# A change to a kernel

A Trainium2 kernel in Tile. Each change is traced through the code before it is run; then its result is given, and at the end why.

## The inputs

From the reference program:

~~~python
kernel_name = 'mk_conv_attn_hybrid_d4_conv_nhwc128_369ff0'
~~~

The reference program's inputs, by name, type and shape:

~~~text
x: float32 [4, 64, 64, 128]
L0_conv_w_in: float32 [128, 512]
L0_conv_conv_w: float32 [3, 3, 1, 256]
L0_conv_conv_b: float32 [256]
L0_conv_w_xproj: float32 [256, 40]
L0_conv_w_dt: float32 [8, 256]
L0_conv_b_dt: float32 [256]
L0_conv_A_log: float32 [256, 16]
L0_conv_D_param: float32 [256]
L0_conv_ln_w: float32 [256]
L0_conv_ln_b: float32 [256]
L0_conv_w_out: float32 [256, 128]
L1_conv_Wf: float32 [128, 128]
L1_conv_bf: float32 [128]
L1_conv_Wi: float32 [128, 128]
L1_conv_bi: float32 [128]
L1_conv_Wd: float32 [128, 128]
L1_conv_bd: float32 [128]
L1_conv_A_real: float32 [64, 7, 7]
L1_conv_A_imag: float32 [64, 7, 7]
L1_conv_B_real: float32 [64, 7, 7]
L1_conv_B_imag: float32 [64, 7, 7]
L2_attn_rotation_params: float32 [16384]
L2_attn_entangle_params: float32 [16384]
L2_attn_Wq: float32 [128, 128]
L2_attn_Wk: float32 [128, 128]
L2_attn_Wv: float32 [128, 128]
L2_ffn_gate_w: float32 [64, 128]
L2_ffn_gate_b: float32 [64]
L2_ffn_weight1: float32 [64, 129, 512]
L2_ffn_weight2: float32 [64, 513, 128]
L3_attn_w_down: float32 [16, 128]
L3_attn_b_down: float32 [16]
L3_attn_in_proj_w: float32 [48, 16]
L3_attn_in_proj_b: float32 [48]
L3_attn_out_proj_w: float32 [16, 16]
L3_attn_out_proj_b: float32 [16]
L3_attn_w_up: float32 [128, 16]
L3_attn_b_up: float32 [128]
L3_attn_gate: float32 [1]
L3_attn_ln_gamma: float32 [128]
L3_attn_ln_beta: float32 [128]
L3_ffn_router_w: float32 [128, 8]
L3_ffn_router_b: float32 [8]
L3_ffn_expert_w: float32 [8, 128, 128]
L3_ffn_expert_b: float32 [8, 128]
~~~

## The kernel

This version passes the check below. Parts that the changes do not touch are left out, as marked.

~~~python
from contextlib import ExitStack
import concourse.bass as bass
from concourse import mybir
from concourse.masks import make_identity
F32 = mybir.dt.float32
U32 = mybir.dt.uint32
AF = mybir.ActivationFunctionType
ALU = mybir.AluOpType
AX = mybir.AxisListType
PSUM = bass.MemoryType.PSUM
DRAM = bass.MemoryType.DRAM
P = 128
B = 4
HW = 64
S = HW * HW
NT = S // P
D = 128
BLK = 512
NBLK = S // BLK
DI = 256
NST = 16
RANK = 8
TC = 64
NCHUNK = S // TC
NH0 = NST // 2
QC = 4
CG = 32
PADW = HW + 2
C = 64
KS = 7
STEPS = 16
UT = 8
E2 = 64
H2 = 512
EG = 4
DK = 16
NH = 4
HD = 4
WIN = 144
STRIDE = 72
HALF = 72
NW = (S - WIN) // STRIDE + 1
COVER = (NW - 1) * STRIDE + WIN
GW = 3
E3 = 8
def tl(pool, shape, tag, dtype=F32, bufs=None):
    return pool.tile(shape, dtype, name=tag, tag=tag, bufs=bufs)
class Common:
    def __init__(self, ctx, tc, cst):
        self.tc, self.nc = tc, tc.nc
        nc = tc.nc
        pool = ctx.enter_context(tc.tile_pool(name="common", bufs=1))
        self.pool = pool
        self.ident = tl(pool, [P, P], "ident")
        make_identity(nc, self.ident)
        self.gmat = tl(pool, [P, P], "gmat")
        nc.sync.dma_start(self.gmat, cst["gmat"])
        self.ones = tl(pool, [P, P], "ones")
        nc.vector.memset(self.ones, 1.0)
        self.eps5 = tl(pool, [P, 1], "eps5")
        nc.vector.memset(self.eps5, 1e-5)
        self.tiny = tl(pool, [P, 1], "tiny")
        nc.vector.memset(self.tiny, 1e-8)
    def rsqrt(self, out, var, tmp):
        nc = self.nc
        nc.scalar.activation(tmp, var, AF.Sqrt, bias=self.eps5[:, 0:1])
        nc.vector.reciprocal(out, tmp)
    def load_transposed(self, dst, src, pool, pp, tag, cols=P):
        nc = self.nc
        rows = src.shape[0]
        w = tl(pool, [P, P], "lt_in")
        nc.sync.dma_start(w[0:rows, 0:cols], src)
        ps = tl(pp, [P, BLK], tag)
        nc.tensor.transpose(ps[0:cols, 0:rows], w[0:rows, 0:cols], self.ident[0:rows, 0:rows])
        nc.vector.tensor_copy(dst, ps[0:cols, 0:rows])
    def transpose4(self, dst, src, pp, tag, act):
        nc = self.nc
        ps = tl(pp, [P, BLK], tag)
        for i in range(4):
            nc.tensor.transpose(ps[:, i * P : (i + 1) * P], src[:, i, :], self.ident)
        if act:
            nc.scalar.copy(dst, ps)
        else:
            nc.vector.tensor_copy(dst, ps)
    def group_norm(self, xT, stats, pool, pp, tag):
# ... lines 86 to 117 left out
            )
def softplus(nc, out, x, u, w):
    nc.scalar.activation(u, u, AF.Exp, scale=-1.0)
    nc.vector.tensor_scalar(w, u, 1.0, None, ALU.add)
    nc.vector.scalar_tensor_tensor(u, w, 1.0, u, ALU.subtract, ALU.subtract)
    nc.scalar.activation(w, w, AF.Ln)
    nc.vector.scalar_tensor_tensor(out, x, 0.0, u, ALU.max, ALU.subtract)
    nc.vector.tensor_tensor(out, out, w, ALU.add)
def layer0(cm, x, W, x1, also, kept):
    tc, nc = cm.tc, cm.nc
    wl = kept.enter_context(tc.tile_pool(name="l0k", bufs=1))
    dr = kept.enter_context(tc.tile_pool(name="l0dram", bufs=2, space=DRAM))
    with ExitStack() as ctx:
        ctx.enter_context(nc.allow_non_contiguous_dma(reason="parameters laid over partitions"))
        wp = ctx.enter_context(tc.tile_pool(name="l0w", bufs=1))
        big = ctx.enter_context(tc.tile_pool(name="l0big", bufs=3))
        tmp = ctx.enter_context(tc.tile_pool(name="l0t", bufs=10))
        t4 = ctx.enter_context(tc.tile_pool(name="l0t4", bufs=4))
        yb = ctx.enter_context(tc.tile_pool(name="l0y", bufs=2))
        p2 = ctx.enter_context(tc.tile_pool(name="l0p2", bufs=2))
        db = ctx.enter_context(tc.tile_pool(name="l0db", bufs=3, space=PSUM))
        pp = ctx.enter_context(tc.tile_pool(name="l0pp", bufs=1, space=PSUM))
        w_in = tl(wp, [P, 4 * P], "w_in")
        nc.sync.dma_start(w_in, W["w_in"])
        w_xp = tl(wp, [P, 2, RANK + 2 * NST], "w_xp")
        nc.sync.dma_start(w_xp, W["w_xproj"].rearrange("(h p) o -> p h o", p=P))
        w_dt = tl(wp, [RANK, DI], "w_dt")
        nc.sync.dma_start(w_dt, W["w_dt"])
        w_out = tl(wl, [P, 2, D], "w_out")
        nc.sync.dma_start(w_out, W["w_out"].rearrange("(h p) o -> p h o", p=P))
        vec = tl(wl, [P, 5, 2], "vec")
        for i, name in enumerate(("conv_b", "b_dt", "D_param", "ln_w", "ln_b")):
            nc.sync.dma_start(vec[:, i, :], W[name].rearrange("(h p) -> p h", p=P))
        A = tl(wp, [P, 2, 2, NH0], "A")
        for p in range(2):
            nc.sync.dma_start(
                A[p * TC : (p + 1) * TC].rearrange("p h g n -> p (h g) n"),
                W["A_log"][:, p * NH0 : (p + 1) * NH0].rearrange("(g d) n -> d g n", d=TC),
            )
        nc.scalar.activation(A, A, AF.Exp)
        nc.vector.tensor_scalar(A, A, -1.0, None, ALU.mult)
        d4 = tl(wp, [P, 2], "d4")
        nc.vector.tensor_scalar(d4, vec[:, 2, :], 4.0, None, ALU.mult)
        avg = tl(wl, [P, P], "avg")
        nc.vector.memset(avg, 1.0 / DI)
        mask = tl(wp, [P, TC], "mask")
        nc.vector.tensor_copy(mask[0:TC, :], cm.ident[0:TC, 0:TC])
        nc.vector.tensor_copy(mask[TC:P, :], cm.ident[TC:P, TC:P][:, ::-1])
        flip = tl(wp, [P, P], "flip")
        nc.vector.memset(flip, 0.0)
        for p in range(2):
            half = slice(p * TC, (p + 1) * TC)
            nc.vector.tensor_copy(flip[half, half], cm.ident[half, half][:, ::-1])
        both = tl(wp, [P, TC], "both")
        nc.vector.tensor_copy(both[0:TC, :], cm.ident[0:TC, 0:TC])
        nc.vector.tensor_copy(both[TC:P, :], cm.ident[TC:P, TC:P])
        cdiag = tl(wp, [3 * CG, 8, 3, CG], "cdiag")
        three = tl(wp, [3 * CG, CG], "three")
        cw = tl(wp, [3 * CG, 3, 8], "cw")
        for dy in range(3):
            rows = slice(dy * CG, (dy + 1) * CG)
            nc.vector.tensor_copy(three[rows], cm.ident[rows, rows])
            for dx in range(3):
                nc.sync.dma_start(
                    cw[rows, dx, :], W["conv_w"][dy, dx, 0].rearrange("(g p) -> p g", p=CG)
                )
        for g in range(8):
            for dx in range(3):
                nc.scalar.activation(
                    cdiag[:, g, dx, :], three, AF.Copy, scale=cw[:, dx, g : g + 1]
                )
        dA = []
        for i in range(2):
            t = tl(wp, [P, QC, 2, NH0, TC], f"dA{i}")
            for c in range(QC):
                nc.vector.memset(t[:, c, :, :, 0:1], 0.0)
            dA.append(t)
        yp = tl(pp, [P, 2, 2, TC], "yp")
        BT = tl(wp, [P, NCHUNK, NST], "BT")
        xc_d = tl(dr, [8, CG, PADW * PADW + 2], "xc_d", bufs=1)
        padded = []
        for i in range(2):
            t = tl(wp, [P, 8, PADW], f"padded{i}")
            nc.vector.memset(t, 0.0)
            padded.append(t)
        for h in range(2):
            frame = xc_d[4 * h : 4 * h + 4].rearrange("g p s -> (g p) s")
            line = padded[h].rearrange("p r w -> p (r w)")
            nc.sync.dma_start(frame[:, 0:PADW], line[:, 0:PADW])
            nc.sync.dma_start(frame[:, (PADW - 1) * PADW :], line[:, 0 : PADW + 2])
        dg_d = tl(dr, [NCHUNK, P, NST * TC], "dg_d", bufs=1)
        img = {}
        def begin(b):
            img[b] = {
                "zs": tl(dr, [P, 2, S], "zs"),
                "dl": tl(dr, [2, P, S], "dl_d"),
                "ct": tl(dr, [NCHUNK, NST, TC], "ct_d"),
                "xT": tl(dr, [2, S, P], "xT_d"),
                "dT": tl(dr, [2, NCHUNK, 2, TC, P], "dT_d"),
                "y0": tl(dr, [P, 2, S], "y0_d"),
                "yr": tl(dr, [P, 2, S], "yr_d"),
            }
        def tokens(b, k, pool=tmp):
            xb = tl(pool, [P, 4, D], "t2k")
            nc.sync.dma_start(
                xb, x[b, k * BLK : (k + 1) * BLK, :].rearrange("(t p) c -> p t c", p=P)
            )
            return xb
        def turned(ps, src):
            for i in range(4):
                nc.tensor.transpose(ps[:, i * P : (i + 1) * P], src[:, i, :], cm.ident)
        def front(b, bank):
            begin(b)
            stats = tl(p2, [P, NBLK, 6], "gn_st", bufs=1)
            xb = tokens(b, 0)
            for k in range(NBLK):
                ps = bank()
                turned(ps, xb)
                nc.vector.bn_stats(stats[:, k, :], ps)
                xb = tokens(b, (k + 1) % NBLK)
                yield
            mv = tl(p2, [P, 2], "gn_mv", bufs=1)
            nc.vector.bn_aggr(mv, stats)
            yield
            pm = bank()
            nc.tensor.matmul(pm[:, 0:1], lhsT=cm.gmat, rhs=mv[:, 0:1], start=True, stop=True)
            gm = tl(p2, [P, 4], "gn_s", bufs=1)
            nc.vector.tensor_copy(gm[:, 0:1], pm[:, 0:1])
            dv = tl(p2, [P, 2], "gn_d", bufs=1)
            nc.vector.tensor_tensor(dv[:, 0:1], mv[:, 0:1], gm[:, 0:1], ALU.subtract)
            nc.vector.scalar_tensor_tensor(
                dv[:, 1:2], dv[:, 0:1], dv[:, 0:1], mv[:, 1:2], ALU.mult, ALU.add
            )
            yield
            pv = bank()
            nc.tensor.matmul(pv[:, 0:1], lhsT=cm.gmat, rhs=dv[:, 1:2], start=True, stop=True)
# ... lines 254 to 259 left out
            for k in range(NBLK):
                cols = slice(k * BLK, (k + 1) * BLK)
                ps = bank()
                turned(ps, xb)
# ... lines 264 to 270 left out
                for i in (2, 3, 0, 1):
# ... lines 272 to 275 left out
                    if i > 1:
                        t = tl(tmp, [P, BLK], "t2k")
                        nc.scalar.activation(t, ps, AF.Silu)
                        nc.sync.dma_start(img[b]["zs"][:, i - 2, cols], t)
                    else:
                        nc.scalar.copy(
                            padded[i][:, :, 1 : HW + 1], ps.rearrange("p (r w) -> p r w", w=HW)
# ... lines 283 to 289 left out
        def shifted(i, pool, tag):
            k, h = divmod(i, 2)
            x3 = [tl(pool, [3 * CG, 2, 8 * PADW], tag) for _ in range(2)]
            for dy in range(3):
                s0 = (8 * k + dy) * PADW
                for i in range(2):
                    nc.sync.dma_start(
                        x3[i][dy * CG : (dy + 1) * CG],
                        xc_d[4 * h + 2 * i : 4 * h + 2 * i + 2, :, s0 : s0 + 8 * PADW]
                        .rearrange("g p s -> p g s"),
                    )
            return x3
        def middle(b, bank, pool, tag, ahead):
            ready = [shifted(i, pool, tag) for i in range(ahead)]
            for k in range(NBLK):
                cols = slice(k * BLK, (k + 1) * BLK)
                xa = []
                for h in range(2):
# ... lines 308 to 328 left out
                    for i in range(4):
                        nc.tensor.transpose(
                            ps[:, i * P : (i + 1) * P], xa[h][:, i * P : (i + 1) * P], cm.ident
                        )
                    t = tl(tmp, [P, 4, P], "t2k")
# ... lines 334 to 338 left out
                ps = bank()
                n = RANK + 2 * NST
                for h in range(2):
                    nc.tensor.matmul(
# ... lines 343 to 350 left out
                nc.sync.dma_start(
                    img[b]["ct"][8 * k : 8 * k + 8].rearrange("c n t -> n c t"),
                    xd[RANK + NST : n, :].rearrange("n (c t) -> n c t", t=TC),
                )
                yield
                ps = bank()
                pb = ps[:, 0 : 8 * NST].rearrange("p (c n) -> p c n", n=NST)
                for c in range(8):
                    for j in range(2):
                        nc.tensor.matmul(
                            pb[j * TC : (j + 1) * TC, c, :],
                            lhsT=xr[0:n, c, :] if j else xd[0:n, c * TC : (c + 1) * TC],
                            rhs=cm.ident[0:n, RANK : RANK + NST], start=True, stop=True,
                        )
                nc.vector.tensor_copy(BT[:, 8 * k : 8 * k + 8, :], pb)
# ... lines 366 to 391 left out
                for h in range(2):
                    t = None
                    for j in range(2):
                        ps = bank()
                        if j == 0:
                            for i in range(4):
                                nc.tensor.transpose(
                                    ps[:, i * P : (i + 1) * P], rs[h][:, i * P : (i + 1) * P],
                                    cm.ident,
                                )
                        else:
                            nc.tensor.matmul(
                                ps, lhsT=flip, rhs=t.rearrange("p t c -> p (t c)"),
# ... lines 405 to 414 left out
        def back(b, bank, tmp=tmp, t4=t4):
            def fetched(k, *names):
                ts = [tl(t4, [P, 2, BLK], "t4k") for _ in names]
                for t, name in zip(ts, names):
                    nc.sync.dma_start(t, img[b][name][:, :, k * BLK : (k + 1) * BLK])
                return ts
            (y0,) = fetched(0, "y0")
            yield
            for k in range(NBLK):
                cols = slice(k * BLK, (k + 1) * BLK)
                xr = tokens(b, k, tmp)
                y, zl = fetched(k, "yr", "zs")
# ... lines 427 to 475 left out
        def place(I):
            u, c = divmod(I, NCHUNK)
            return divmod(u, 2) + (c,)
        def views(t, c):
            return (
                t[:, c * TC : (c + 1) * TC],
                t[:, c::TC],
                t[:, S - (c + 1) * TC : S - c * TC],
                t[:, TC - 1 - c :: TC],
            )
        def load(q):
            b, h, c = place(q * QC)
            cols = slice(c * TC, (c + QC) * TC)
            dp = tl(p2, [P, 2, QC, TC], "dp")
            for p in range(2):
                nc.sync.dma_start(
                    dp[p * TC : (p + 1) * TC].rearrange("p g c t -> p g (c t)"),
                    img[b]["dl"][h, :, cols].rearrange("(g d) t -> d g t", d=TC),
                )
            return {"dp": dp, "dA": dA[q % 2], "h": h}
        def begun(w):
            h, dp = w["h"], w["dp"]
            a0 = tl(p2, [P, QC, 2, NH0], "a0")
            for g in range(2):
                nc.gpsimd.tensor_tensor(
                    a0[:, :, g, :], A[:, h, g, :].unsqueeze(1).to_broadcast([P, QC, NH0]),
                    dp[:, g, :, 0:1].to_broadcast([P, QC, NH0]), ALU.mult,
                )
            w["a0"] = a0
        def decay(w, part):
            for gn in range(4 * part, 4 * part + 4):
                g, n = divmod(gn, NH0)
                nc.scalar.activation(
                    w["dA"][:, :, g, n, 1:], w["dp"][:, g, :, 1:],
                    AF.Exp, scale=A[:, w["h"], g, n : n + 1],
                )
        def fetch(I):
            b, h, c = place(I)
            ct = tl(p2, [P, NH0, TC], "ct", bufs=4)
            for p in range(2):
                nc.sync.dma_start(
                    ct[p * TC : (p + 1) * TC].rearrange("p n t -> p (n t)"),
                    img[b]["ct"][c, p * NH0 : (p + 1) * NH0, :].rearrange("n t -> (n t)")
                    .unsqueeze(0).to_broadcast([TC, NH0 * TC]),
                )
            xo = tl(p2, [P, 2, P], "xo", bufs=3)
            dt = tl(p2, [P, P], "dt", bufs=3)
            nc.sync.dma_start(dt, img[b]["dT"][h, c].rearrange("j r c -> (j r) c"))
            xT = img[b]["xT"][h]
            rows = (
                slice(c * TC, (c + 1) * TC), slice(c, S, TC),
                slice(S - (c + 1) * TC, S - c * TC), slice(TC - 1 - c, S, TC),
            )
            for j in range(2):
                for kp in range(2):
                    nc.sync.dma_start(
                        xo[j * TC : (j + 1) * TC, kp, :], xT[rows[2 * j + kp], :]
                    )
            dg = tl(p2, [P, NST, TC], "dg", bufs=3)
            if h:
                nc.sync.dma_start(dg, dg_d[c].rearrange("p (n t) -> p n t", t=TC))
            inp[I] = {"ct": ct, "xo": xo, "dg": dg, "dt": dt}
        def first(w):
            nc.scalar.activation(w["a0"], w["a0"], AF.Exp)
        def start(I):
            b, h, c = place(I)
            return {"c": c, "h": h, "w": quads[I // QC], **inp.pop(I)}
        def diagonal(q):
            if q["h"]:
                return
            for n in range(NST):
                nc.scalar.activation(
                    q["dg"][:, n, :], mask, AF.Copy, scale=BT[:, q["c"], n : n + 1]
                )
            nc.sync.dma_start(dg_d[q["c"]], q["dg"].rearrange("p n t -> p (n t)"))
        def inputs(q):
            q["du"] = tl(p2, [P, 2, P], "du")
            nc.vector.tensor_tensor(
                q["du"], q["xo"], q["dt"].unsqueeze(1).to_broadcast([P, 2, P]), ALU.mult
            )
        def products(q, kp):
            bs = [tl(db, [P, 2 * NH0, TC], "db") for _ in range(2)]
            for g in range(2):
                for j in range(2):
                    half = slice(j * TC, (j + 1) * TC)
                    for p in range(2):
                        nc.tensor.matmul(
                            bs[j][p * TC : (p + 1) * TC, g * NH0 : (g + 1) * NH0, :],
                            lhsT=q["du"][half, kp, g * TC : (g + 1) * TC],
                            rhs=q["dg"][half, p * NH0 : (p + 1) * NH0, :],
                            start=True, stop=True,
                        )
            return bs
        def scan(I, q, kp, bs, st, old, new):
            c = q["c"]
            us = slice(2 * kp, 2 * kp + 2)
            for j in range(2):
                u = 2 * kp + j
                if c:
                    nc.vector.tensor_tensor(
                        bs[j][:, :, 0], bs[j][:, :, 0], old[:, u, :], ALU.add
                    )
                nc.vector.tensor_tensor_scan(
                    st[:, u].rearrange("p n t -> p (n t)"),
                    q["w"]["dA"][:, c % QC].rearrange("p g n t -> p (g n t)"),
                    bs[j].rearrange("p n t -> p (n t)"),
                    0.0, ALU.mult, ALU.add,
                )
            if c + 1 < NCHUNK:
                nc.gpsimd.tensor_tensor(
                    new[:, us, :], st[:, us, :, TC - 1],
                    quads[(I + 1) // QC]["a0"][:, (c + 1) % QC]
                    .rearrange("p g n -> p (g n)").unsqueeze(1)
                    .to_broadcast([P, 2, 2 * NH0]),
                    ALU.mult,
                )
            sv = st[:, us].rearrange("p j (g n) t -> p (j g) (n t)", g=2)
            nc.gpsimd.tensor_tensor(
                sv, sv,
                q["ct"].rearrange("p n t -> p (n t)").unsqueeze(1)
                .to_broadcast([P, 4, NH0 * TC]),
                ALU.mult,
            )
        def total(I, part):
            b, h, c = place(I)
            st = states[I]
            if part == 0:
                if c % 8 == 0:
                    for i in range(2):
                        ys[i] = tl(yb, [P, 8 * TC], f"yr{i}")
                if c % (NCHUNK // 2) == 0:
                    ys[2] = tl(yb, [P, HW, TC], "yc")
            for n in range(4 * part, 4 * part + 4):
                for p in range(2):
                    nc.tensor.matmul(
                        yp[p * TC : (p + 1) * TC], lhsT=both,
                        rhs=st[:, :, p * NH0 + n, :], start=(n == 0), stop=(n == NH0 - 1),
                    )
            if part == 0:
                return
            r = c % 8
# ... lines 617 to 620 left out
            for j in range(2):
                for kp in range(2):
                    yj = yp[:, kp, j, :]
                    nc.scalar.copy(vs[2 * j + kp], yj[:, ::-1] if j else yj)
            del states[I]
            if r == 7:
                for i, r0 in enumerate((c - 7, NCHUNK - 1 - c)):
                    to = img[b]["yr"][:, h, r0 * TC : (r0 + 8) * TC]
                    if c < NCHUNK // 2:
                        nc.sync.dma_start(to, ys[i])
                    else:
                        nc.gpsimd.dma_start(to, ys[i], accum_op=ALU.add)
            if c % (NCHUNK // 2) == NCHUNK // 2 - 1:
                for r in range(2):
                    rows = slice(r * S // 2, (r + 1) * S // 2)
                    nc.gpsimd.dma_start(
                        img[b]["y0"][:, h, rows],
                        ys[2].rearrange("p r w -> p (r w)")[:, rows], accum_op=ALU.add,
                    )
        def turn_bank():
            return tl(db, [P, BLK], "db")
        def own_bank():
            return tl(pp, [P, BLK], "bg")
        def run(*gens):
            for g in gens:
                yield from g
        for _ in run(front(0, turn_bank), middle(0, turn_bank, t4, "t4k", 2)):
            pass
        N = 2 * B * NCHUNK
        states, quads, inp, ys = {}, {0: load(0), 1: load(1)}, {}, [None] * 3
        carry = None
        begun(quads[0])
        first(quads[0])
        for part in range(4):
            decay(quads[0], part)
        fetch(0)
        fetch(1)
        nxt = start(0)
        diagonal(nxt)
        inputs(nxt)
        beside, clock = None, [0]
        def wait(I):
            while clock[0] < I:
                yield
        engines = {mybir.EngineType.PE, mybir.EngineType.Activation, mybir.EngineType.DVE}
        with tc.manual_schedule(engines=engines):
            for I in range(N):
                b, h, c = place(I)
                clock[0] = I
                if h == 0 and c == 5:
                    gens = [back(b - 1, own_bank) if b else also(
                        padded[0][:, 0:4, 1 : HW + 1], tmp, t4, own_bank
                    )]
                    if b + 1 < B:
                        gens += [
                            front(b + 1, own_bank), wait(I - c + NCHUNK),
                            middle(b + 1, own_bank, t4, "t4k", 2),
                        ]
                    beside = run(*gens)
                if h and c == NCHUNK - QC - 1:
                    for _ in beside:
                        pass
                now, nxt = nxt, None
                if c % QC == QC - 1 and I + QC + 1 < N:
                    quads[I // QC + 2] = load(I // QC + 2)
                if c % QC == 0:
                    quads.pop(I // QC - 1, None)
                w = quads.get(I // QC + 1)
                if I + 2 < N:
                    fetch(I + 2)
                st = tl(big, [P, 4, 2 * NH0, TC], "big")
                states[I] = st
                new = tl(p2, [P, 4, 2 * NH0], "cy")
                if I + 1 < N:
                    nxt = start(I + 1)
                    diagonal(nxt)
                bs = products(now, 0)
                scan(I, now, 0, bs, st, carry, new)
                if I > 1:
                    total(I - 2, 0)
                if beside:
                    next(beside, None)
                if w:
                    if c % QC == 1:
# ... lines 705 to 707 left out
                    decay(w, c % QC)
                bs = products(now, 1)
                if nxt:
                    inputs(nxt)
                scan(I, now, 1, bs, st, carry, new)
                if beside:
                    next(beside, None)
                if I > 1:
                    total(I - 2, 1)
                if beside and h == 0 and c % 4 == 2:
                    next(beside, None)
                carry = new
            for I in range(N - 2, N):
                for part in range(2):
                    total(I, part)
        return lambda bank, tmp, t4: back(B - 1, bank, tmp, t4)
def spectra(cm, W, cst, sp_d, kern, tmp, t4, bank):
# ... lines 725 to 739 left out
    def table(k):
        dft = tl(tmp, [P, BLK], "t2k")
        nc.sync.dma_start(dft, cst["dft"][:, k * BLK : (k + 1) * BLK])
        return dft
    dft = table(0)
    tiny = cm.tiny[:, 0:1]
    for k in range(NBLK):
# ... lines 747 to 776 left out
        nc.vector.tensor_tensor(w[:, 0], w[:, 3], w[:, 0], ALU.mult)
        u, half = divmod(k, 2)
        tok = slice(4 * half, 4 * half + 4)
        nc.sync.dma_start(sp_d[:, u, 0:4, tok].rearrange("p a t c -> p a (t c)"), pl)
        nc.sync.dma_start(sp_d[:, u, 4, tok].rearrange("p t c -> p (t c)"), w[:, 0])
        yield
def recurrence_and_attention(cm, x1, W, V, G, sp_d, x2, xh_d, lg_d, last):
    tc, nc = cm.tc, cm.nc
    with ExitStack() as ctx:
        ctx.enter_context(nc.allow_non_contiguous_dma(reason="parameters laid over partitions"))
        wp = ctx.enter_context(tc.tile_pool(name="rw", bufs=1))
        wcat = tl(wp, [P, 3, P], "wcat")
        bcat = tl(wp, [P, 3, P], "bcat")
        for i, name in enumerate(("f", "i", "d")):
            nc.sync.dma_start(wcat[:, i, :], W["W" + name])
            nc.sync.dma_start(bcat[:, i, :], W["b" + name].unsqueeze(0).to_broadcast([P, P]))
        nc.vector.tensor_scalar(bcat[:, 0, :], bcat[:, 0, :], 2.0, None, ALU.add)
        wq = tl(wp, [P, P], "wq")
        wk = tl(wp, [P, P], "wk")
# ... lines 796 to 804 left out
        with tc.tile_pool(name="rwp", bufs=2) as lp, tc.tile_pool(
            name="rwps", bufs=2, space=PSUM
        ) as pp:
            foldT = tl(lp, [P, P], "foldT", bufs=1)
            neg = tl(lp, [1, P], "neg", bufs=1)
            nc.vector.memset(neg, -1.0)
            nc.vector.tensor_copy(foldT, cm.ident)
            nc.sync.dma_start(foldT[P - 1 : P, 0 : P - 1], neg[:, 0 : P - 1])
            nc.vector.memset(foldT[:, P - 1 : P], 0.0)
            def product(dst, lhsT, rhs):
                ps = tl(pp, [P, BLK], "mm")
                nc.tensor.matmul(ps[:, 0:P], lhsT=lhsT, rhs=rhs, start=True, stop=True)
                nc.vector.tensor_copy(dst, ps[:, 0:P])
# ... lines 818 to 820 left out
            ):
                a, b, c = [tl(lp, [P, P], f"lw{i}") for i in range(3)]
                cm.load_transposed(a, V[pre].rearrange("(d e) -> d e", e=D), lp, pp, "mm")
                cm.load_transposed(b, V[name], lp, pp, "mm")
                product(c, a, b)
                product(dst, foldT, c)
# ... lines 827 to 830 left out
            b = tl(lp, [P, P], "lw1")
            cm.load_transposed(b, V["Wv"], lp, pp, "mm")
            product(wv[:, 0:D], foldT, b)
            nc.vector.tensor_copy(wv[:, D : D + 1], cm.ident[:, P - 1 : P])
            cm.load_transposed(gwT, G["gate_w"], lp, pp, "mm")
        bp = ctx.enter_context(tc.tile_pool(name="rb", bufs=2))
        up = ctx.enter_context(tc.tile_pool(name="ru", bufs=1))
        p2 = ctx.enter_context(tc.tile_pool(name="r2", bufs=2))
        ep = ctx.enter_context(tc.tile_pool(name="re", bufs=3))
        qk = ctx.enter_context(tc.tile_pool(name="rqk", bufs=4, space=PSUM))
        avp = ctx.enter_context(tc.tile_pool(name="rav", bufs=2, space=PSUM))
        bg = ctx.enter_context(tc.tile_pool(name="rbg", bufs=1, space=PSUM))
        dr = ctx.enter_context(tc.tile_pool(name="rdram", bufs=2, space=DRAM))
        img = {}
        def free_bank():
            return tl(qk, [P, BLK], "qk")
        def own_bank():
            return tl(bg, [P, BLK], "bg")
        def block_bank():
            return tl(bg, [P, BLK], "blk")
        def rows(a, b, k):
            return a[b, k * BLK : (k + 1) * BLK, :].rearrange("(t p) c -> p t c", p=P)
        def turned(ps, src):
            for i in range(4):
                nc.tensor.transpose(ps[:, i * P : (i + 1) * P], src[:, i, :], cm.ident)
        def inverse_root(out, var):
            nc.vector.tensor_scalar(out, var, 1e-5, None, ALU.add)
            nc.gpsimd.tensor_tensor(
                out, out, qrow[:, P - 1 : P].to_broadcast([P, out.shape[1]]), ALU.pow
            )
        def query(b, k, bank):
            cols = slice(k * BLK, (k + 1) * BLK)
            ps = bank()
            xT = img[b]["xT"][:, cols]
# ... lines 865 to 876 left out
        def prepare(b, bank):
            me = img[b] = {
                "x": tl(bp, [P, NT, D], "x"), "xT": tl(bp, [P, S], "xT"),
                "nk": tl(bp, [P, NT], "nk"), "t": tl(dr, [1, S, D], "t"), "a": {},
            }
            stats = tl(up, [P, NBLK, 6], "gn_st")
# ... lines 883 to 915 left out
            for i in range(2):
                nc.vector.tensor_scalar(
                    both[:, i, :], cm.ident, gm[:, 2 + i : 3 + i], None, ALU.mult
                )
            yield
# ... lines 921 to 932 left out
        def unit(b, u, bank, gm, both):
            me = img[b]
            us = slice(u * UT, (u + 1) * UT)
            sh = [P, UT, 2, C]
            xt = tl(p2, [P, UT, D], "xt")
# ... lines 938 to 965 left out
            def fl(a):
                return a.rearrange("p t r c -> p (t r c)")
            def fh(a):
                return a.rearrange("p t c -> p (t c)")
            def rc(a):
                return a.rearrange("p t (r c) -> p t r c", c=C)
            fg, ig, h = [rc(z[:, i]) for i in range(3)]
            xn, t1, t2 = [tl(up, sh, n) for n in ("xn", "t1", "t2")]
            def tt(out, a, b, op):
                nc.vector.tensor_tensor(out, a, b, op)
                return out
# ... lines 977 to 983 left out
            yield
            nc.vector.tensor_scalar(fl(t2), fl(t1), 1.0, None, ALU.add)
            yield
            yield
# ... lines 988 to 1000 left out
            def both2(a):
                return a.unsqueeze(2).to_broadcast(sh)
# ... lines 1003 to 1017 left out
            yield
            def half(tag):
                return tl(up, [P, UT, C], tag)
            def stt(out, a, x, b, op0, op1):
                nc.vector.scalar_tensor_tensor(fh(out), fh(a), x, fh(b), op0, op1)
                return out
            def square(out, a):
                nc.scalar.activation(fh(out), fh(a), AF.Square)
                return out
            fr, fi = fg[:, :, 0, :], fg[:, :, 1, :]
            de = tt(half("de"), fr, fi, ALU.mult)
            tt(de, de, n2, ALU.mult)
            yield
            tr = tt(half("tr"), fr, fi, ALU.add)
            tt(tr, tr, ar, ALU.mult)
            yield
            trq = square(half("trq"), tr)
            deq = square(half("deq"), de)
            b1 = stt(half("b1"), tr, 1.0, de, ALU.add, ALU.mult)
            yield
            tt(t1, inp, both2(ar), ALU.mult)
# ... lines 1039 to 1042 left out
            yield
            tr2 = stt(half("tr2"), de, -2.0, trq, ALU.mult, ALU.add)
            tr2q = square(half("tr2q"), tr2)
            de4 = square(half("de4"), deq)
            yield
            p1 = stt(trq, tr, 1.0, trq, ALU.add, ALU.add)
# ... lines 1049 to 1055 left out
            tr4q = square(deq, tr4)
            pm = tt(half("pm"), tr, tr2, ALU.mult)
            yield
            qm = tt(tr2, tr2, de, ALU.add)
# ... lines 1060 to 1075 left out
            yield
            bs = tt(tr, tr, be, ALU.mult)
            tt(bs, bs, al, ALU.subtract)
            yield
            tt(bs, bs, p1, ALU.mult)
            stt(be, b1, 1.0, be, ALU.subtract, ALU.mult)
            yield
            tt(bs, bs, be, ALU.subtract)
            yield
            tt(t1, t1, fg, ALU.mult)
# ... lines 1086 to 1088 left out
            yield
            tt(t1, t1, both2(bs), ALU.mult)
            yield
            tt(inp, inp, xt.rearrange("p t (r c) -> p t r c", c=C), ALU.add)
# ... lines 1093 to 1121 left out
            for i in range(2):
                k = 2 * u + i
                cols = slice(k * BLK, (k + 1) * BLK)
                ps = bank()
                turned(ps, x[:, 4 * k : 4 * k + 4, :])
# ... lines 1127 to 1131 left out
                for j in range(4):
                    tok = slice(j * P, (j + 1) * P)
                    nc.tensor.matmul(
                        ps[:, tok], lhsT=me["xT"][:, cols][:, tok], rhs=wk, start=True, stop=True
# ... lines 1136 to 1144 left out
                yield
            nc.vector.tensor_scalar(me["nk"][:, us], me["nk"][:, us], -1.0, None, ALU.mult)
            yield
        def finish(b, k):
# ... lines 1149 to 1172 left out
        def gate(b, k):
# ... lines 1174 to 1198 left out
            yield
            half = slice(b % 2 * E2, (b % 2 + 1) * E2)
            ps = block_bank()
            nc.tensor.matmul(ps[half, :], lhsT=gwT, rhs=xhT, start=True, stop=True)
            lg = tl(p3, [P, BLK], "lg")
            nc.scalar.activation(lg[half, :], ps[half, :], AF.Identity, bias=gb[half, :])
            nc.sync.dma_start(lg_d[half, b // 2, k * BLK : (k + 1) * BLK], lg[half, :])
            yield
        with ExitStack() as l0:
            tmp = l0.enter_context(tc.tile_pool(name="rl2k", bufs=5))
            t4 = l0.enter_context(tc.tile_pool(name="rl4k", bufs=4))
            turn = [0]
            def either_bank():
                turn[0] += 1
                return own_bank() if turn[0] % 2 else block_bank()
            rest = last(either_bank, tmp, t4)
            for i, _ in enumerate(prepare(0, free_bank)):
                if i % 2:
                    next(rest, None)
            for _ in rest:
                pass
        p3 = ctx.enter_context(tc.tile_pool(name="r3", bufs=2))
        NP = NT // 2
        seq = [(b, k, p) for b in range(B) for k in range(NBLK) for p in range(NP)]
        avs, res, es, done = {}, {}, {}, {}
        own, side = None, iter(())
        def scores(g):
            b, k, p = seq[g]
# ... lines 1227 to 1239 left out
        def steps(*gens):
            for s in gens:
                yield from s
        engines = {mybir.EngineType.PE, mybir.EngineType.Activation, mybir.EngineType.DVE}
        with tc.manual_schedule(engines=engines):
            scores(0)
# ... lines 1246 to 1248 left out
            for g, (b, k, p) in enumerate(seq):
                if k == 0 and p == 0:
                    own = prepare(b + 1, own_bank) if b + 1 < B else iter(())
                if p == 0:
                    for _ in side:
# ... lines 1254 to 1265 left out
                    avs[b, k] = tl(avp, [P, BLK], "av")
                if p == NP - 3 and k == NBLK - 1:
                    for _ in own:
                        pass
                if g + 2 < len(seq):
                    scores(g + 2)
                next(own, None)
                if g + 2 < len(seq):
                    nc.scalar.activation(es[g + 2], es[g + 2], AF.Exp)
                next(own, None)
                e = es.pop(g)
                for j in range(2):
# ... lines 1278 to 1282 left out
                    if j == 0 or p % 2:
                        next(own, None)
                next(side, None)
            for _ in steps(finish(*seq[-1][0:2]), gate(*seq[-1][0:2])):
                pass
def experts(cm, W, xa, xh_d, lg_d, x2):
    tc, nc = cm.tc, cm.nc
    NC2 = H2 // P
    with ExitStack() as ctx:
        ctx.enter_context(nc.allow_non_contiguous_dma(reason="small rows"))
        wl = ctx.enter_context(tc.tile_pool(name="xwl", bufs=5))
        wp = ctx.enter_context(tc.tile_pool(name="xw", bufs=1))
        mm = ctx.enter_context(tc.tile_pool(name="xmm", bufs=6, space=PSUM))
        acc = ctx.enter_context(tc.tile_pool(name="xacc", bufs=2, space=PSUM))
        dr = ctx.enter_context(tc.tile_pool(name="xdram", bufs=1, space=DRAM))
# ... lines 1298 to 1319 left out
        AHEAD = 5
# ... lines 1321 to 1323 left out
        with tc.tile_pool(name="xb", bufs=1) as bp, tc.tile_pool(name="x2", bufs=2) as p2:
            for pr in range(2):
# ... lines 1326 to 1331 left out
                nc.vector.reciprocal(sm[:, 2:3], sm[:, 1:2])
                nc.vector.tensor_scalar(lg, lg, sm[:, 2:3], None, ALU.mult)
                top = tl(p2, [P, 8], "top")
                nc.vector.max(top, lg)
# ... lines 1336 to 1339 left out
                for k in range(NBLK):
# ... lines 1341 to 1349 left out
                    cm.transpose4(
                        wT.rearrange("p a c -> p (a c)"),
                        lg[:, k * BLK : (k + 1) * BLK].rearrange("p (a c) -> p a c", c=P),
                        mm, "mm", act=True,
                    )
                    for j in range(4):
                        for i in range(2):
                            half = slice(i * E2, (i + 1) * E2)
                            nc.tensor.matmul(
                                po[half, 0:D], lhsT=wT[:, j, half], rhs=xs[i][:, j, :],
                                start=(4 * k + j == 0), stop=(4 * k + j == NT - 1),
                            )
                pe = tl(p2, [P, D], "pe")
                nc.scalar.copy(pe, po[:, 0:D])
                ps = tl(mm, [P, BLK], "mm")
                nc.tensor.transpose(ps[:, 0:P], pe, cm.ident)
                nc.vector.tensor_copy(
                    pooled[:, :, 2 * pr : 2 * pr + 2],
                    ps[:, 0:P].rearrange("p (i e) -> p e i", e=E2),
                )
        oe_d = tl(dr, [B, E2, D], "oe_d")
        oute = tl(wp, [P, 2, D], "oute")
        with tc.tile_pool(name="xh", bufs=3) as hp:
            for e0 in range(0, E2, EG):
                w1, w2, b1 = ready.pop(0)
                ph = tl(mm, [P, H2], "mm")
                for j in range(EG):
                    nc.tensor.matmul(
# ... lines 1378 to 1384 left out
                hT = tl(hp, [P, NC2, P], "hT")
                cm.transpose4(hT.rearrange("p c h -> p (c h)"), hh, mm, "mm", act=False)
                po = tl(acc, [P, BLK], "acc")
                for c in range(NC2):
                    for j in range(EG):
                        col = slice(32 * j, 32 * j + 32)
                        nc.tensor.matmul(
                            po[col, 0:D], lhsT=hT[:, c, col], rhs=w2[:, j, c, :],
# ... lines 1393 to 1405 left out
        with tc.tile_pool(name="xt", bufs=6) as tp:
            for b in range(B):
                half = slice((b % 2) * E2, (b % 2 + 1) * E2)
                for k in range(NBLK):
                    t = tl(tp, [P, 4, D], "t")
                    nc.sync.dma_start(
                        t, xa[b, k * BLK : (k + 1) * BLK, :].rearrange("(t p) c -> p t c", p=P)
                    )
                    ps = tl(mm, [P, 4, D], "mm")
                    for i in range(4):
                        tok = slice((4 * k + i) * P, (4 * k + i + 1) * P)
                        nc.tensor.matmul(
                            ps[:, i, :], lhsT=wt[half, b // 2, tok], rhs=oute[half, b // 2, :],
                            start=True, stop=True,
                        )
# ... lines 1421 to 1424 left out
def layer3(cm, W, M, cst, x2, out):
    tc, nc = cm.tc, cm.nc
    R = DK + 1
    G = 4
    NM = (NW + G - 1) // G
    QC = 96
    QN = 2 * WIN // QC
    with ExitStack() as ctx:
        ctx.enter_context(nc.allow_non_contiguous_dma(reason="parameters laid over partitions"))
        wp = ctx.enter_context(tc.tile_pool(name="cw", bufs=1))
        bp = ctx.enter_context(tc.tile_pool(name="cb", bufs=1))
        p2 = ctx.enter_context(tc.tile_pool(name="c2", bufs=2))
        tp = ctx.enter_context(tc.tile_pool(name="ct", bufs=2))
        qp = ctx.enter_context(tc.tile_pool(name="cq", bufs=2))
        ep = ctx.enter_context(tc.tile_pool(name="ce", bufs=10))
        sp = ctx.enter_context(tc.tile_pool(name="cs", bufs=2, space=PSUM))
        pp = ctx.enter_context(tc.tile_pool(name="cp", bufs=2, space=PSUM))
        op = ctx.enter_context(tc.tile_pool(name="co", bufs=1, space=PSUM))
        xp = ctx.enter_context(tc.tile_pool(name="cx", bufs=1, space=PSUM))
        dr = ctx.enter_context(tc.tile_pool(name="cdram", bufs=2, space=DRAM))
        wdT = tl(wp, [P, DK], "wdT")
        cm.load_transposed(wdT, W["w_down"], p2, pp, "mm")
        bdn = tl(wp, [P, DK], "bdn")
        nc.sync.dma_start(bdn, W["b_down"].unsqueeze(0).to_broadcast([P, DK]))
# ... lines 1449 to 1466 left out
        SQ = S // 4
        at = tl(wp, [P, SQ], "at")
# ... lines 1469 to 1523 left out
        def own_bank():
            return tl(xp, [P, BLK], "x")
        def shared_bank():
            return tl(pp, [P, BLK], "mm")
        def free_bank():
            return tl(sp, [P, 2, BLK], "s")[:, 0, :]
        def rows(a, b, k):
            return a[b, k * BLK : (k + 1) * BLK, :].rearrange("(t p) c -> p t c", p=P)
        def block(a, b, k, tag="tin"):
            t = tl(tp, [P, 4, D], tag)
            nc.sync.dma_start(t, rows(a, b, k))
            return t
# ... lines 1536 to 1551 left out
        def normalise(dst, src, rs):
            for i in range(4):
                nc.scalar.activation(
                    dst[:, i, :], src[:, i, :], AF.Identity,
                    bias=rs[:, 1, i : i + 1], scale=rs[:, 0, i : i + 1],
                )
        def turned4(ps, src):
            for i in range(4):
                nc.tensor.transpose(ps[:, i * P : (i + 1) * P], src[:, i, :], cm.ident)
# ... lines 1561 to 1615 left out
                def three():
                    return bank()[:, 0 : GW * WIN].rearrange("p (m q) -> p m q", q=WIN)
# ... lines 1618 to 1819 left out
        NB = NBLK // 2
        NTH = NT // 2
        def chosen(b, bank):
            me = img[b]
            for half in range(2):
                yield from some(me["t"], b, NB * half, bank)
# ... lines 1826 to 1933 left out
        AHEAD = 4
        LAST = B * NM
        light, heavy = [], []
        def step(todo):
            while todo:
                try:
                    next(todo[0])
                    return
                except StopIteration:
                    todo.pop(0)
        def passed(b, bank):
            yield from back(b, bank)
            if b + 1 < B:
                heavy.append(chosen(b, own_bank))
        def last():
            for half in range(2):
                while img[B - 1].get("done", 0) < NB * (half + 1):
                    yield
                yield from some(img[B - 1]["t"], B - 1, NB * half, free_bank)
# ... lines 1953 to 1995 left out
def hybrid_kernel(tc, I, cst, out):
    def part(prefix):
        return {k[len(prefix) :]: v for k, v in I.items() if k.startswith(prefix)}
    nc = tc.nc
    x = I["x"].rearrange("b r w c -> b (r w) c")
    out = out.rearrange("b r w c -> b (r w) c")
    with ExitStack() as ctx:
        cm = Common(ctx, tc, cst)
        dram = ctx.enter_context(tc.tile_pool(name="x1", bufs=1, space=DRAM))
        x1 = tl(dram, [B, S, D], "x1")
        sp_d = tl(dram, [P, NT // UT, 5, UT, C], "sp_d")
        def also(*a):
            return spectra(cm, part("L1_conv_"), cst, sp_d, *a)
# ... lines 2009 to 2020 left out
_INS = (
# ... lines 2022 to 2034 left out
_OUT = (B, HW, HW, D)
def _constants():
    import numpy as np
    gmat = np.kron(np.eye(P // 4), np.full((4, 4), 0.25)).astype(np.float32)
    iota = np.tile(np.arange(E3, dtype=np.float32), (P, 1))
# ... lines 2040 to 2049 left out
def kernel(**inputs):
# ... lines 2051 to 2055 left out
    arrays, I, cst = {}, {}, {}
    for group, names in ((I, {n: inputs[n] for n in _INS}), (cst, _constants())):
        for name, a in names.items():
            a = np.ascontiguousarray(a)
            arrays[f"in_{name}"] = a
            group[name] = nc.dram_tensor(
                f"in_{name}", a.shape, mybir.dt.from_np(a.dtype), kind="ExternalInput"
            ).ap()
    out = nc.dram_tensor("out_0", _OUT, F32, kind="ExternalOutput").ap()
# ... lines 2065 to 2069 left out
~~~

## The check

Each version is built for the chip and then run in the instruction-level simulator with its race detector on. The run must end, and the outputs must be finite and agree with the reference within bounds. A version can fail by a data race, a semaphore race, a deadlock, NaN or inf, wrong values, a read of memory that it has not written, or a refusal by the build. The simulator fills memory that was never written with NaN and refuses most reads of bytes that still belong to an earlier tile. Tile gives a tile its slot at its first write; tiles of one tag take their slots in the order in which the code first writes them, while other ready work may be reordered; a deadlock over slots is found when the kernel is built.

## Change 1, to the kernel above

~~~diff
--- before.py
+++ after.py
@@ -24,6 +24,7 @@
 NCHUNK = S // TC
 NH0 = NST // 2
 QC = 4
+QR = 32
 CG = 32
 PADW = HW + 2
 C = 64
@@ -160,9 +161,11 @@
         nc.vector.tensor_scalar(d4, vec[:, 2, :], 4.0, None, ALU.mult)
         avg = tl(wl, [P, P], "avg")
         nc.vector.memset(avg, 1.0 / DI)
-        mask = tl(wp, [P, TC], "mask")
-        nc.vector.tensor_copy(mask[0:TC, :], cm.ident[0:TC, 0:TC])
-        nc.vector.tensor_copy(mask[TC:P, :], cm.ident[TC:P, TC:P][:, ::-1])
+        mask = tl(wp, [P, QR], "mask")
+        for r in range(4):
+            rows = slice(r * QR, (r + 1) * QR)
+            part = cm.ident[rows, rows]
+            nc.vector.tensor_copy(mask[rows, :], part[:, ::-1] if r > 1 else part)
         flip = tl(wp, [P, P], "flip")
         nc.vector.memset(flip, 0.0)
         for p in range(2):
@@ -205,7 +208,7 @@
             line = padded[h].rearrange("p r w -> p (r w)")
             nc.sync.dma_start(frame[:, 0:PADW], line[:, 0:PADW])
             nc.sync.dma_start(frame[:, (PADW - 1) * PADW :], line[:, 0 : PADW + 2])
-        dg_d = tl(dr, [NCHUNK, P, NST * TC], "dg_d", bufs=1)
+        dg_d = tl(dr, [NCHUNK, P, NST * QR], "dg_d", bufs=1)
         img = {}
         def begin(b):
             img[b] = {
@@ -531,9 +534,9 @@
                     nc.sync.dma_start(
                         xo[j * TC : (j + 1) * TC, kp, :], xT[rows[2 * j + kp], :]
                     )
-            dg = tl(p2, [P, NST, TC], "dg", bufs=3)
+            dg = tl(p2, [P, NST, QR], "dg", bufs=3)
             if h:
-                nc.sync.dma_start(dg, dg_d[c].rearrange("p (n t) -> p n t", t=TC))
+                nc.sync.dma_start(dg, dg_d[c].rearrange("p (n t) -> p n t", t=QR))
             inp[I] = {"ct": ct, "xo": xo, "dg": dg, "dt": dt}
         def first(w):
             nc.scalar.activation(w["a0"], w["a0"], AF.Exp)
@@ -553,18 +556,33 @@
             nc.vector.tensor_tensor(
                 q["du"], q["xo"], q["dt"].unsqueeze(1).to_broadcast([P, 2, P]), ALU.mult
             )
+        def after(later, earlier):
+            tc.add_manual_dep(
+                later.ins, earlier.ins.name,
+                mybir.DependencyInfo(
+                    mybir.DependencyClass.Sync, mybir.DependencyReason.DATA
+                ),
+                reason="row groups of one bank",
+            )
         def products(q, kp):
             bs = [tl(db, [P, 2 * NH0, TC], "db") for _ in range(2)]
-            for g in range(2):
-                for j in range(2):
-                    half = slice(j * TC, (j + 1) * TC)
-                    for p in range(2):
-                        nc.tensor.matmul(
-                            bs[j][p * TC : (p + 1) * TC, g * NH0 : (g + 1) * NH0, :],
-                            lhsT=q["du"][half, kp, g * TC : (g + 1) * TC],
-                            rhs=q["dg"][half, p * NH0 : (p + 1) * NH0, :],
-                            start=True, stop=True,
-                        )
+            mm = None
+            for half in range(2):
+                for i in range(8):
+                    j, r, p = i // 4, i // 2 % 2, i % 2
+                    g = r ^ half
+                    rows = slice((2 * j + r) * QR, (2 * j + r + 1) * QR)
+                    t0 = (r ^ j) * QR
+                    prev, mm = mm, nc.tensor.matmul(
+                        bs[j][
+                            p * TC : (p + 1) * TC, g * NH0 : (g + 1) * NH0, t0 : t0 + QR
+                        ],
+                        lhsT=q["du"][rows, kp, g * TC : (g + 1) * TC],
+                        rhs=q["dg"][rows, p * NH0 : (p + 1) * NH0, :],
+                        start=True, stop=True,
+                    )
+                    if half and i == 0:
+                        after(mm, prev)
             return bs
         def scan(I, q, kp, bs, st, old, new):
             c = q["c"]
~~~

### Trace

1. The diff, in order:
- `QR = 32` is added.
- `mask` goes from [P, TC] to [P, QR], filled by four DVE copies of 32x32 blocks of `cm.ident`, the last two reversed.
- DRAM `dg_d` goes to [NCHUNK, P, NST*QR].
- In `fetch`, tag "dg" (bufs=3) goes to [P, NST, QR] and its reload uses `t=QR`.
- `after` adds a Sync edge between two instructions.
- `products` issues 16 matmuls of K=32 where there were 8 of K=64, into the same two "db" tiles. The first matmul of the second eight gets an edge from the last of the first eight.

2. The mask. For r=0, rows 0..31 hold mask[i, t] = 1 at t=i. For r=1, rows 32..63 hold the same block, since `cm.ident[rows, rows]` lies on the diagonal. For r=2 and 3 it is `part[:, ::-1]`, so the 1 of local row i is at t=31-i. Every row of all 128 is written. Starts are 0, 32, 64, 96, the same for input and output, with one SBUF input each. The 19-line stretch holding `group_norm` and the omitted parts of `front`, `middle` and `back` cannot be checked for another reader of `mask`; the printed reader is `diagonal`.

3. Names. `rows` and `part` are now also set in the mask loop of `layer0`'s body. `fetch` and `total` assign their own `rows`, `decay` and `total` take `part` as a parameter, and `products` assigns `rows` locally. The `half` of `products` is now an integer, used only in `r ^ half` and `if half and i == 0`. No closure picks up a stale value.

4. The diagonal and its DRAM copy. `q["dg"][:, n, :]` is [P, 32], as is `mask`; all 16 n are written. The store flattens to 512 elements and `dg_d[c]` is [P, 512]. For h=1 the load views 512 as (16, 32). Image 0, h=0, c=0 stores; I=64 loads c=0. The c=63 chunk is stored from I=63 and fetched for I=127, the fetch being written at I=125. The store/load relation on `dg_d[c]` is by tile access as before, and both ends changed shape together. A tile of tag "dg" shrinks, so space is not a question.

5. Do the new blocks land at the right t? The old mask for j=1 put row 64+i at t=63-i.
- j=0, r=0: rows 0..31, t0=0, so t=i.
- j=0, r=1: rows 32..63, t0=32, so t=32+i'.
- j=1, r=0: rows 64..95, t0=(0^1)*32=32, so t=32+31-i'=63-i'.
- j=1, r=1: rows 96..127, t0=0, t=31-i', and the old rule with i=32+i' gives 31-i'.

All four agree. The products dropped were multiplications by zero, so no partial sum is missing and `start=True, stop=True` on each is right.

6. Is every element of `bs` written before the scan? For fixed j, p, g, half 0 takes r=g and half 1 takes r=g^1. Both t0 values occur, so 64 columns of each n are covered. Over j, p, g that is 8 pairs, which is the 16 matmuls. Operand shapes: output [64, 8, 32], lhsT [32, 64], rhs [32, 8, 32]; 256 moving columns. The output's 32-element runs lie inside one bank: `g*NH0*TC` is 512 fp32, so g picks the bank exactly.

7. Are the operands legal? lhsT and rhs share start 0, 32, 64 or 96; outputs start at 0 or 64 with 64 partitions. The TensorE page of the Trainium skill puts row and column starts at 0/32/64/96 and describes both groups as 4-bit masks, so 32 rows by 64 columns at (96, 64) fits. Stride inside the output is unit, so the 8-byte pairs are contiguous.

8. Does a later `start=True` damage the first half of a bank? Bank (j=0, g=0) gets t 0..31 from row group 0 in half 0 and t 32..63 from row group 1 in half 1. The second clears the bank's bits in those quadrants, not the data, and no later matmul adds to the first columns. The data survive.

9. Row groups in one bank. The PSUM page warns that two TensorE writes from different row tiles of one tiling mode into one bank and quadrant collide, and that software must order them. By hand, half 0:
- i=0,1: rows 0, bank (0,0).
- i=2,3: rows 32, bank (0,1).
- i=4,5: rows 64, bank (1,0).
- i=6,7: rows 96, bank (1,1).

Four row groups, four banks. The two p values share a row group and write different quadrants. Half 1:
- i=0,1: rows 0, bank (0,1).
- i=2,3: rows 32, bank (0,0).
- i=4,5: rows 64, bank (1,1).
- i=6,7: rows 96, bank (1,0).

Again distinct within the half. Across halves every bank changes row group, so queue order alone would not do.

10. Does `after(mm, prev)` close that? The tuple assignment `prev, mm = mm, nc.tensor.matmul(...)` evaluates the old `mm` first, so at half=1, i=0 `prev` is half 0's i=7. The edge is of class Sync, not NoSync, so it calls for a wait on completion. Matmuls complete in program order on this engine, so completion of i=7 covers i=0..6. Half 1's i=1..7 sit behind the waiting i=0 in the same queue. The argument order matches how an edge "to" an earlier instruction "from" a later one is recorded, so no backward wait arises. On a same-engine edge, a tick that the engine has not observed still yields a wait. An unseen elision there would be the way to lose this; nothing printed shows one.

11. Between calls. "db" has three slots of two banks, and each call takes two. A slot is refilled only after the DVE scan that read it, and that scan waited for its matmuls. Half 0 of a new call therefore meets no unfinished row group of an old one. `yp` and "bg" are other banks.

12. DVE beside PE. The scan for j=0 needs half 1's i=0..3; meanwhile i=4..7 write `bs[1]`, other banks. The add on `bs[j][:, :, 0]` reads t=0, written by r=0 for j=0 and r=1 for j=1, both before the tile's last writer. No shared bank is open.

13. Could the wait deadlock? i=7 needs `du`, `dg` and slots for both tiles, nothing from half 1. Half 0 touches both `bs` tiles, so slots are taken in the order 0 then 1, as before. No cycle forms under the manual order.

14. Weighing: indices, coverage and shapes agree. The riskiest new access is half 1's first write into bank (0,1) from row group 0 after row group 1, closed by `if half and i == 0: after(mm, prev)` with a Sync class. The remaining doubt is how the builder treats that same-engine edge, and any unprinted use of `mask`. The forecast is that the version will pass.

Verdict before the run: it passes the check (chance of passing: 79 in 100).

### Result

The version failed with a data race.

~~~text
PsumBankConflict: PSUM bank conflict (core 0): PE WRITE(db_1820) and the earlier PE WRITE(db_1820) both use PSUM bank 3, partitions 0-31, and nothing orders them: the earlier instruction is PE instruction #597 and engine PE is only synchronized with PE instructions through #594. PSUM collision: two Tensor Engine matmuls from different row tiles (stationary operands at SBUF partitions 32 and 0, tiling mode 32x64) write the same PSUM bank quadrant (partitions 0-63 and 0-63) without ordering. The PE array runs different row tiles of one tiling mode concurrently; on trn2 this is NRT error 1004 (PSUM_COLLISION) at 4 or more fp32 columns per matmul and silently wrong sums at 1-2 columns.
Prior Instruction I-1824 :  PE Matmult out=[dt.float32@db_1820_set+544:[[1024, 64], [64, 8], [1, 32]]] in=[dt.float32@dg_1757_set+16384:[[512, 32], [1, 256]], dt.float32@du_1786_set+8256:[[256, 32], [1, 64]]] start_tensor_calc=True stop_tensor_calc=True tile_size=(32, 64) tile_position=(32, 0) 
Current Instruction I-1830 :  PE Matmult out=[dt.float32@db_1820_set+512:[[1024, 64], [64, 8], [1, 32]]] in=[dt.float32@dg_1757_set:[[512, 32], [1, 256]], dt.float32@du_1786_set+64:[[256, 32], [1, 64]]] start_tensor_calc=True stop_tensor_calc=True tile_size=(32, 64) tile_position=(0, 0) 
~~~

## Trying a fix

Step 10 found the place but trusted the edge. The current write, I-1830 at offset 512, is half 1's i=0; the prior, I-1824 (#597) at 544, is half 0's i=2. PE is synchronized only through #594, before the call, so `after(mm, prev)` gave no completion wait; a repair must route it through DVE.

~~~diff
--- before.py
+++ after.py
@@ -567,12 +567,14 @@
         def products(q, kp):
             bs = [tl(db, [P, 2 * NH0, TC], "db") for _ in range(2)]
-            mm = None
             for half in range(2):
+                if half:
+                    seen = tl(p2, [P, 1], "seen")
+                    turn = nc.vector.tensor_copy(seen, bs[0][:, NH0, QR : QR + 1])
                 for i in range(8):
-                    j, r, p = i // 4, i // 2 % 2, i % 2
+                    j, r, p = (i // 4) ^ (1 - half), i // 2 % 2, i % 2
                     g = r ^ half
                     rows = slice((2 * j + r) * QR, (2 * j + r + 1) * QR)
                     t0 = (r ^ j) * QR
-                    prev, mm = mm, nc.tensor.matmul(
+                    mm = nc.tensor.matmul(
                         bs[j][
                             p * TC : (p + 1) * TC, g * NH0 : (g + 1) * NH0, t0 : t0 + QR
@@ -583,5 +585,5 @@
                     )
                     if half and i == 0:
-                        after(mm, prev)
+                        after(mm, turn)
             return bs
         def scan(I, q, kp, bs, st, old, new):
~~~

Half 0 now ends in bank (0,1). The DVE copy reads a column that its last two matmuls wrote, so it waits for all eight. Half 1 opens in that same bank, behind the copy by bank tracking and by a cross-engine edge. New risks are the swapped first writes of the two "db" tiles and the return value of the copy. The scratch column is far smaller than the space that "dg" gave back. A pass is likely. Chance of passing: 86 in 100.

The patched version passed the check.

The run confirms that ordering through DVE clears the conflict; the patched version was not run on a chip. The patch cures the fault: the first matmul of half 1 waits until half 0 has finished, as the change intended. It also swaps the first writes of the "db" tiles. Neither the swap, the copy nor the retargeted `after` was tested alone. Another place to mend is the layout of `bs`: one bank per half of t would keep one row group in each bank. The words "a repair must route it through DVE" are therefore too strict.

## Why change 1 failed

The deciding rule is on the PSUM page of the Trainium skill: different row tiles of one tiling mode may not write one bank quadrant unordered. Before the change, the j=0 rows went only to `bs[0]` and the j=1 rows only to `bs[1]`, so no bank changed row group within a call. A chip would be exposed too: each matmul streams 256 columns, and that page reports the error from 4 up.

The trace in hindsight. Step 9 found the exact hazard and said that queue order would not do. Step 10 then closed it falsely: "The edge is of class Sync, not NoSync, so it calls for a wait on completion." That a class name becomes a semaphore wait between two PE instructions was assumed. The printed call shows only a recorded dependency, while Tile leaves two TensorE accesses to one bank in queue order.

Its sentence that on a same-engine edge "a tick that the engine has not observed still yields a wait" is false here. Step 10 even named the possible elision and dismissed it because nothing printed showed one. Its point that matmuls complete in program order is sound, but it helps only once something waits for the last of them, as the DVE copy of the patched version does.

Step 13 reasoned about a wait that never took effect. Two smaller slips remain. The "19-line stretch" of step 2 is 32 lines (86 to 117). The claim of step 12, "both before the tile's last writer", fails for j=1, where half 1's i=7 writes t=0 and is that last writer.

To carry over. When a change makes different row groups of one tiling mode write one PSUM bank quadrant, look for something that makes PE wait until the earlier group has finished, such as a DVE read of its last output that the next group waits for; a manual Sync edge between two PE instructions did not provide it.
